# A change to a kernel

A Trainium2 kernel in Tile for eight cores. Each change is traced through the code before it is run; then its result is given, and at the end why.

## The reference

~~~python
import numpy as np
import jax
import jax.numpy as jnp
def _softmax(x, axis=-1):
    return jax.nn.softmax(x, axis=axis)
def _gelu(x):
    return jax.nn.gelu(x, approximate=True)
def _silu(x):
    return jax.nn.silu(x)
def _sigmoid(x):
    return jax.nn.sigmoid(x)
def _layernorm(x, axis=-1, eps=1e-5):
    m = jnp.mean(x, axis=axis, keepdims=True)
    v = jnp.var(x, axis=axis, keepdims=True)
    return (x - m) / jnp.sqrt(v + eps)
def _scatter_add(tgt, idx, src, axis=0):
    return tgt.at[idx].add(src)
def _segment_sum(src, seg, n):
    return jax.ops.segment_sum(src, seg, n)
kernel_name = 'mk_conv_seq_d1_conv_nhwc256_f00ea6'
def setup_float32(seed: int = 0):
    np.random.seed(seed)
    _w = jnp.asarray
    def _rec_inputs():
        import jax
        import jax.numpy as jnp
        _gk = jax.random.key(0)
        x = -0.0003929 + 0.9999 * jax.random.normal(jax.random.fold_in(_gk, 1), (16, 64, 64, 256), jnp.float32)
        return x
    x = _rec_inputs()
    def _L0_conv_setup():
        import jax, jax.numpy as jnp
        import numpy as np
        NUM_HEADS = 8
        KERNEL = 3
        def _arsinh_norm(x, w, b):
            return w * jnp.arcsinh(x) + b
        def _nbr_idx(L, k):
            start = jnp.clip(jnp.arange(L) - k // 2, 0, L - k)
            return start[:, None] + jnp.arange(k)
        def _na2d(x, qkv_w, qkv_b, proj_w, proj_b, num_heads=NUM_HEADS, k=KERNEL):
            B, H, W, C = x.shape
            hd = C // num_heads
            qkv = x @ qkv_w + qkv_b
            q, kk, v = jnp.split(qkv, 3, axis=-1)
            q = q.reshape(B, H, W, num_heads, hd) * hd ** (-0.5)
            kk = kk.reshape(B, H, W, num_heads, hd)
            v = v.reshape(B, H, W, num_heads, hd)
            ri = _nbr_idx(H, k)[:, None, :, None]
            ci = _nbr_idx(W, k)[None, :, None, :]
            nb_k = kk[:, ri, ci].reshape(B, H, W, k * k, num_heads, hd)
            nb_v = v[:, ri, ci].reshape(B, H, W, k * k, num_heads, hd)
            scores = jnp.einsum('bijnd,bijmnd->bijnm', q, nb_k)
            attn = jax.nn.softmax(scores, axis=-1)
            out = jnp.einsum('bijnm,bijmnd->bijnd', attn, nb_v).reshape(B, H, W, C)
            return out @ proj_w + proj_b
        key = jax.random.key(0)
        ks = jax.random.split(key, 8)
        B, H, W, C = (16, 64, 64, 256)
        s = 0.02
        return {'h': jax.random.normal(ks[0], (B, H, W, C), dtype=jnp.float32), 'qkv_w': jax.random.normal(ks[1], (C, 3 * C), dtype=jnp.float32) * s, 'qkv_b': jnp.zeros((3 * C,), jnp.float32), 'proj_w': jax.random.normal(ks[2], (C, C), dtype=jnp.float32) * s, 'proj_b': jnp.zeros((C,), jnp.float32), 'n1_w': jnp.ones((C,), jnp.float32), 'n1_b': jnp.zeros((C,), jnp.float32), 'n2_w': jnp.ones((C,), jnp.float32), 'n2_b': jnp.zeros((C,), jnp.float32), 'mlp_w1': jax.random.normal(ks[3], (C, 2 * C), dtype=jnp.float32) * s, 'mlp_b1': jnp.zeros((2 * C,), jnp.float32), 'mlp_w2': jax.random.normal(ks[4], (2 * C, C), dtype=jnp.float32) * s, 'mlp_b2': jnp.zeros((C,), jnp.float32)}
    _L0_conv_all = _L0_conv_setup()
    _L0_conv_in = {k: v for k, v in _L0_conv_all.items() if k in ('qkv_w', 'qkv_b', 'proj_w', 'proj_b', 'n1_w', 'n1_b', 'n2_w', 'n2_b', 'mlp_w1', 'mlp_b1', 'mlp_w2', 'mlp_b2', )}
    del _L0_conv_all
    return {
        "x": x,
        "L0_conv_qkv_w": _L0_conv_in["qkv_w"],
        "L0_conv_qkv_b": _L0_conv_in["qkv_b"],
        "L0_conv_proj_w": _L0_conv_in["proj_w"],
        "L0_conv_proj_b": _L0_conv_in["proj_b"],
        "L0_conv_n1_w": _L0_conv_in["n1_w"],
        "L0_conv_n1_b": _L0_conv_in["n1_b"],
        "L0_conv_n2_w": _L0_conv_in["n2_w"],
        "L0_conv_n2_b": _L0_conv_in["n2_b"],
        "L0_conv_mlp_w1": _L0_conv_in["mlp_w1"],
        "L0_conv_mlp_b1": _L0_conv_in["mlp_b1"],
        "L0_conv_mlp_w2": _L0_conv_in["mlp_w2"],
        "L0_conv_mlp_b2": _L0_conv_in["mlp_b2"],
    }
def reference_float32(x, L0_conv_qkv_w, L0_conv_qkv_b, L0_conv_proj_w, L0_conv_proj_b, L0_conv_n1_w, L0_conv_n1_b, L0_conv_n2_w, L0_conv_n2_b, L0_conv_mlp_w1, L0_conv_mlp_b1, L0_conv_mlp_w2, L0_conv_mlp_b2):
    import jax
    import jax.numpy as jnp
    def _L0_conv_ref(h, qkv_w, qkv_b, proj_w, proj_b, n1_w, n1_b, n2_w, n2_b, mlp_w1, mlp_b1, mlp_w2, mlp_b2):
        import jax, jax.numpy as jnp
        import numpy as np
        NUM_HEADS = 8
        KERNEL = 3
        def _arsinh_norm(x, w, b):
            return w * jnp.arcsinh(x) + b
        def _nbr_idx(L, k):
            start = jnp.clip(jnp.arange(L) - k // 2, 0, L - k)
            return start[:, None] + jnp.arange(k)
        def _na2d(x, qkv_w, qkv_b, proj_w, proj_b, num_heads=NUM_HEADS, k=KERNEL):
            B, H, W, C = x.shape
            hd = C // num_heads
            qkv = x @ qkv_w + qkv_b
            q, kk, v = jnp.split(qkv, 3, axis=-1)
            q = q.reshape(B, H, W, num_heads, hd) * hd ** (-0.5)
            kk = kk.reshape(B, H, W, num_heads, hd)
            v = v.reshape(B, H, W, num_heads, hd)
            ri = _nbr_idx(H, k)[:, None, :, None]
            ci = _nbr_idx(W, k)[None, :, None, :]
            nb_k = kk[:, ri, ci].reshape(B, H, W, k * k, num_heads, hd)
            nb_v = v[:, ri, ci].reshape(B, H, W, k * k, num_heads, hd)
            scores = jnp.einsum('bijnd,bijmnd->bijnm', q, nb_k)
            attn = jax.nn.softmax(scores, axis=-1)
            out = jnp.einsum('bijnm,bijmnd->bijnd', attn, nb_v).reshape(B, H, W, C)
            return out @ proj_w + proj_b
        h1 = _arsinh_norm(h, n1_w, n1_b)
        h = h + _na2d(h1, qkv_w, qkv_b, proj_w, proj_b)
        h2 = _arsinh_norm(h, n2_w, n2_b)
        ff = jax.nn.gelu(h2 @ mlp_w1 + mlp_b1, approximate=False) @ mlp_w2 + mlp_b2
        return h + ff
    def _gn(v, G=32, eps=1e-5):
        B_, H_, W_, C_ = v.shape
        g = v.reshape(B_, H_, W_, G, C_ // G)
        m = jnp.mean(g, axis=(1, 2, 4), keepdims=True)
        s = jnp.var(g, axis=(1, 2, 4), keepdims=True)
        return ((g - m) / jnp.sqrt(s + eps)).reshape(v.shape)
    def _ln_c(v, eps=1e-6):
        m = jnp.mean(v, axis=-1, keepdims=True)
        s = jnp.var(v, axis=-1, keepdims=True)
        return (v - m) / jnp.sqrt(s + eps)
    def _ln_t(v, eps=1e-5):
        m = jnp.mean(v, axis=-1, keepdims=True)
        s = jnp.var(v, axis=-1, keepdims=True)
        return (v - m) / jnp.sqrt(s + eps)
    def _to_tokens(v):
        B_, H_, W_, C_ = v.shape
        return v.reshape(B_, H_ * W_, C_)
    def _from_tokens(t, like):
        return t.reshape(like.shape)
    x = _L0_conv_ref(x, L0_conv_qkv_w, L0_conv_qkv_b, L0_conv_proj_w, L0_conv_proj_b, L0_conv_n1_w, L0_conv_n1_b, L0_conv_n2_w, L0_conv_n2_b, L0_conv_mlp_w1, L0_conv_mlp_b1, L0_conv_mlp_w2, L0_conv_mlp_b2)
    return x
_drawn_inputs = setup_float32
def setup_float32(seed=0):
    import zlib
    import numpy as np
    out = dict(_drawn_inputs(seed))
    spreads = {'L0_conv_qkv_b': (0.0, 0.1),
     'L0_conv_proj_b': (0.0, 0.1),
     'L0_conv_n1_w': (1.0, 0.6),
     'L0_conv_n1_b': (0.0, 0.779),
     'L0_conv_n2_w': (1.0, 0.6),
     'L0_conv_n2_b': (0.0, 0.8),
     'L0_conv_mlp_b1': (0.0, 0.351),
     'L0_conv_mlp_b2': (0.0, 0.1)}
    factors = {}
    for name, (base, spread) in spreads.items():
        noise = np.random.default_rng([zlib.crc32(name.encode()), seed]).standard_normal(out[name].shape)
        drawn = base * np.exp(spread * noise) if base else spread * noise
        out[name] = jnp.asarray(drawn.astype(out[name].dtype))
    for name, factor in factors.items():
        out[name] = (out[name] * factor).astype(out[name].dtype)
    return out
def setup_inputs():
    return {k: jnp.asarray(v).astype(jnp.bfloat16) for k, v in setup_float32(0).items()}
def reference(**inputs):
    out = reference_float32(**{k: v.astype(jnp.float32) for k, v in inputs.items()})
    return jax.tree.map(lambda v: v.astype(jnp.bfloat16), out)
~~~

## The kernel

This version passes the check below.

~~~python
import numpy as np
import concourse.bass as bass
import concourse.tile as tile
from concourse import mybir
from concourse.libnrt import ArmIdentity
from concourse.kernels.custom_comms.operand import get_peer_info
BF = mybir.dt.bfloat16
F32 = mybir.dt.float32
U16 = mybir.dt.uint16
ACT = mybir.ActivationFunctionType
ALU = mybir.AluOpType
POOL = mybir.EngineType.Pool
SP = mybir.EngineType.SP
NARM = 512
Q0 = [0, 9, 18, 27, 36, 45, 54]
QN = [9, 9, 9, 9, 9, 9, 10]
K0 = [0, 8, 17, 26, 35, 44, 53]
STYPE = [0, 1, 1, 1, 1, 1, 2]
SCALE = 32 ** -0.5
BIG = -30000.0
SAFE = 2.0 ** 60
def input_shard_spec():
    return {"x": (("core_a", "core_b", "hbm"), None, None, None)}
def _rel(s, i):
    return min(max(i - 1, 0), 61) - K0[s]
def _mask_tables():
    left = np.zeros((128, 128), np.float32)
    for r in range(9):
        for a in range(11):
            for b in range(11):
                if not (r <= a <= r + 2):
                    left[r, a * 11 + b] = BIG
                if not (r <= b <= r + 2):
                    left[9 + r, a * 11 + b] = BIG
    offs = {}
    cols = []
    o = 0
    for ty, s in ((0, 0), (1, 1), (2, 6)):
        for blk in range(7):
            offs[(ty, blk)] = o
            for i in range(Q0[s], Q0[s] + QN[s]):
                for j in range(Q0[blk], Q0[blk] + QN[blk]):
                    v = np.zeros(32, np.float32)
                    v[_rel(s, i)] = 1.0
                    v[9 + _rel(blk, j)] = 1.0
                    cols.append(v)
                    o += 1
    right = np.stack(cols, axis=1)
    l4 = np.zeros((128, 128), np.float32)
    r4 = np.zeros((128, o), np.float32)
    for g in range(4):
        l4[32 * g:32 * g + 32] = left[:32]
        r4[32 * g:32 * g + 32] = right
    return l4, r4, offs, o
def kernel(tc, ins, outs):
    nc = tc.nc
    I = {k.replace("L0_conv_", ""): v for k, v in ins.items()}
    x2d = I["x"].rearrange("b h w c -> (b h w) c")
    out2d = outs[0].rearrange("b h w c -> (b h w) c")
    l4, r4, moffs, mtot = _mask_tables()
    l4_d = nc.inline_tensor(l4, name="mask_left")
    r4_d = nc.inline_tensor(r4, name="mask_right")
    eye_d = nc.inline_tensor(np.eye(128, dtype=np.float32), name="eye128")
    log2pa = {}
    for k in range(NARM):
        a = ArmIdentity(k, n=NARM)
        log2pa[(a.node_id_4, a.logical)] = a.pa
    from contextlib import ExitStack
    es = ExitStack()
    with es:
        sb = lambda name, bufs: es.enter_context(tc.sbuf_pool(name=name, bufs=bufs))
        order = ExitStack()
        order.enter_context(tc.manual_schedule(engines={mybir.EngineType.Activation, mybir.EngineType.PE}))
        cp = sb("const", 1)
        xp = sb("xp", 16)
        hp = sb("hp", 1)
        h1p = sb("h1p", 3)
        h2p = sb("h2p", 4)
        qkp = sb("qkp", 2)
        vp = sb("vp", 2)
        dp = es.enter_context(tc.tile_pool(name="dp", bufs=1, space=bass.MemoryType.DRAM))
        pp = sb("pp", 2)
        rp = sb("rp", 2)
        tp = sb("tp", 2)
        up = sb("up", 3)
        gp = sb("gp", 3)
        op = sb("op", 2)
        mp = sb("mp", 1)
        sp = sb("sp", 2)
        psS = es.enter_context(tc.psum_pool(name="psS", bufs=1))
        psO = es.enter_context(tc.psum_pool(name="psO", bufs=1))
        psW = es.enter_context(tc.psum_pool(name="psW", bufs=3))
        xT = [[xp.tile([128, 2, 512], BF, name=f"xT{i}_{j}", tag="xT") for j in range(8)] for i in range(2)]
        def load(img):
            for j in range(8):
                nc.sync.dma_start_transpose(xT[img][j][:], x2d[img * 4096 + j * 512: img * 4096 + (j + 1) * 512, :])
        def const(shape, dt, name):
            return cp.tile(shape, dt, name=name)
        wqkv_raw = gp.tile([128, 2, 768], BF, name="wqkv_raw", tag="G")
        w1_raw = gp.tile([128, 2, 512], BF, name="w1_raw", tag="G")
        wqkv = const([128, 2, 768], BF, "wqkv")
        wp = const([128, 2, 256], BF, "wp")
        w1 = const([128, 2, 512], BF, "w1")
        w2 = const([128, 4, 256], BF, "w2")
        vecs = const([128, 18], BF, "vecs")
        vecf = const([128, 18], F32, "vecf")
        b1c = const([128, 4], BF, "b1c")
        stats = const([128, 152], F32, "stats")
        nstat = [0]
        nc.gpsimd.memset(stats[:], 0.0)
        def stat(p):
            nstat[0] += 1
            return stats[:p, nstat[0] - 1:nstat[0]]
        b2b = const([128, 2, 256], BF, "b2b")
        ident = const([128, 128], BF, "ident")
        ml = const([128, 128], BF, "ml")
        mr = const([128, mtot], BF, "mr")
        ones = const([128, 32], BF, "ones")
        qkb = const([128, 2], F32, "qkb")
        pbe = const([128, 2], F32, "pbe")
        b1e = const([128, 4], F32, "b1e")
        vbb = const([128, 2], BF, "vbb")
        SET = "natural_log_exp_and_others"
        def load(img, js):
            for j in js:
                nc.sync.dma_start_transpose(xT[img][j][:], x2d[img * 4096 + j * 512: img * 4096 + (j + 1) * 512, :])
        nc.scalar.preload_act_table_set(SET)
        with nc.allow_non_contiguous_dma("small vectors"):
            vec = lambda nm, c, n, q: q.dma_start(vecs[:, c:c + n], I[nm].rearrange("(m p) -> p m", p=128))
            load(0, range(2))
            vec("n1_w", 0, 2, nc.scalar)
            nc.sync.dma_start(wqkv_raw[:], I["qkv_w"].rearrange("(k p) m -> p k m", p=128))
            vec("n1_b", 2, 2, nc.scalar)
            vec("qkv_b", 8, 6, nc.scalar)
            load(0, range(2, 4))
            nc.gpsimd.dma_start(ml[:], l4_d[:])
            nc.gpsimd.dma_start(mr[:], r4_d[:])
            load(0, range(4, 8))
            vec("n2_w", 4, 2, nc.gpsimd)
            vec("n2_b", 6, 2, nc.gpsimd)
            vec("proj_b", 14, 2, nc.gpsimd)
            nc.gpsimd.dma_start(ident[:], eye_d[:])
            nc.sync.dma_start(wp[:], I["proj_w"].rearrange("(k p) m -> p k m", p=128))
            nc.sync.dma_start(w1_raw[:], I["mlp_w1"].rearrange("(k p) m -> p k m", p=128))
            nc.sync.dma_start(w2[:], I["mlp_w2"].rearrange("(k p) m -> p k m", p=128))
            nc.sync.dma_start(b1c[:], I["mlp_b1"].rearrange("(m p) -> p m", p=128))
            for t in range(2):
                nc.sync.dma_start(b2b[:, t, :], I["mlp_b2"][:].partition_broadcast(128))
        load(1, range(8))
        nc.vector.memset(ones[:], 1.0)
        def fold0():
            nc.vector.tensor_copy(vecf[:, 0:4], vecs[:, 0:4])
            nc.vector.tensor_copy(vecf[:, 8:14], vecs[:, 8:14])
            for k in range(2):
                nc.vector.tensor_scalar(wqkv[:, k, :], wqkv_raw[:, k, :], vecf[:, k:k + 1], None, op0=ALU.mult)
        def fold_bias(dst, w, m, src, add):
            pb = psW.tile([128, 512], F32, name="pw", tag="w")
            for k in range(2):
                nc.tensor.matmul(pb[:, 0:1], w[:, k, m * 128:(m + 1) * 128], src[k], start=(k == 0), stop=(k == 1))
            nc.vector.tensor_tensor(dst, pb[:, 0:1], add, op=ALU.add)
        def fold1():
            n1b = [vecs[:, 2 + k:3 + k] for k in range(2)]
            for m in range(2):
                fold_bias(qkb[:, m:m + 1], wqkv_raw, m, n1b, vecf[:, 8 + m:9 + m])
            for m in range(2):
                fold_bias(vbb[:, m:m + 1], wqkv_raw, 4 + m, n1b, vecf[:, 12 + m:13 + m])
        def fold2():
            nc.vector.tensor_copy(vecf[:, 4:8], vecs[:, 4:8])
            nc.vector.tensor_copy(vecf[:, 14:16], vecs[:, 14:16])
            for k in range(2):
                nc.vector.tensor_scalar(w1[:, k, :], w1_raw[:, k, :], vecf[:, 4 + k:5 + k], None, op0=ALU.mult)
            for m in range(2):
                fold_bias(pbe[:, m:m + 1], wp, m, [vbb[:, k:k + 1] for k in range(2)], vecf[:, 14 + m:15 + m])
            for m in range(4):
                fold_bias(b1e[:, m:m + 1], w1_raw, m, [vecs[:, 6 + k:7 + k] for k in range(2)], b1c[:, m:m + 1])
        class Asinh:
            def __init__(self, dst, src, before=None, sq=None, mul=None):
                self.dst, self.src, self.before = dst, src, before
                self.sq, self.mul = sq or nc.gpsimd, mul or nc.gpsimd
            def prep(self):
                if self.before:
                    self.before()
                self.u = up.tile([128, 2, 512], F32, name="u", tag="u")
                self.sq.tensor_tensor(self.u[:], self.src[:], self.src[:], op=ALU.mult)
            def ln(self):
                nc.scalar.activation(self.u[:], self.u[:], ACT.Ln, bias=1.0)
            def p1(self):
                self.ln()
                self.root()
            def root(self):
                u, x = self.u, self.src
                nc.scalar.activation(u[:], u[:], ACT.Exp, scale=0.5)
                sg = tp.tile([128, 2, 512], BF, name="sg", tag="sg")
                nc.vector.tensor_scalar(sg[:].bitcast(U16), x[:].bitcast(U16), 0x7FFF, None, op0=ALU.bitwise_and)
                nc.vector.tensor_tensor(u[:], sg[:], u[:], op=ALU.add)
            def p2(self):
                u, x = self.u, self.src
                sg = tp.tile([128, 2, 512], BF, name="sn", tag="sn", bufs=3)
                d = self.dst()
                L = tp.tile([128, 2, 512], BF, name="L", tag="L")
                nc.scalar.activation(L[:], u[:], ACT.Ln)
                nc.vector.tensor_scalar(sg[:].bitcast(U16), x[:].bitcast(U16), 0x8000, 0x3F80, op0=ALU.bitwise_and, op1=ALU.bitwise_or)
                v = lambda t: t[:].rearrange("p k (r c) -> p k r c", c=64)
                self.mul.tensor_tensor(d, v(L), v(sg), op=ALU.mult)
        big = lambda nm: hp.tile([128, 64, 2, 64], BF, name=nm)
        Qi, Ki = big("Qi"), big("Ki")
        H1 = {}
        Vd = [dp.tile([4096, 256], BF, name=f"Vd{i}") for i in range(2)]
        A = [big("A")] * 2
        H2 = {}
        G = {}
        def chunk_out(store, img, j, pool, nm):
            def make():
                store[img, j] = h = pool.tile([128, 2, 512], BF, name=nm, tag=nm)
                return h[:].rearrange("p k (r c) -> p k r c", c=64)
            return make
        def a1(img, j, sq=None, mul=None):
            return Asinh(chunk_out(H1, img, j, h1p, "h1"), xT[img][j], sq=sq, mul=mul)
        def proj(img, j):
            for m in range(2):
                ps = psW.tile([128, 512], F32, name="pw", tag="w")
                for hh in range(2):
                    nc.tensor.matmul(ps[:].rearrange("p (r c) -> p r c", c=64), wp[:, hh, m * 128:(m + 1) * 128],
                                     A[img][:, 8 * j:8 * j + 8, hh, :], start=(hh == 0), stop=(hh == 1))
                xt = xT[img][j]
                nc.vector.scalar_tensor_tensor(xt[:, m, :], ps[:], pbe[:, m:m + 1], xt[:, m, :], op0=ALU.add, op1=ALU.add)
        def a2(img, j, sq=None, mul=None):
            return Asinh(chunk_out(H2, img, j, h2p, "h2"), xT[img][j], before=lambda: proj(img, j), sq=sq, mul=mul)
        def qkv(img, j):
            h = H1[img, j]
            Vst = vp.tile([128, 4, 256], BF, name="Vst", tag="Vst")
            def vproj(i):
                ps = psW.tile([128, 512], F32, name="pw", tag="w")
                for t in range(2):
                    for k in range(2):
                        nc.tensor.matmul(ps[:, t * 256:(t + 1) * 256], h[:, k, (2 * i + t) * 128:(2 * i + t + 1) * 128],
                                         wqkv[:, k, 512:768], start=(k == 0), stop=(k == 1))
                nc.vector.tensor_copy(Vst[:, 2 * i:2 * i + 2, :], ps[:].rearrange("p (t c) -> p t c", t=2))
                if i == 1:
                    nc.sync.dma_start(Vd[img][j * 512:(j + 1) * 512, :].rearrange("(t p) c -> p t c", p=128), Vst[:])
            def proj_to(dst, m, bias):
                ps = psW.tile([128, 512], F32, name="pw", tag="w")
                for k in range(2):
                    nc.tensor.matmul(ps[:], wqkv[:, k, m * 128:(m + 1) * 128], h[:, k, :], start=(k == 0), stop=(k == 1))
                d = dst[:, 8 * j:8 * j + 8, m % 2, :]
                p = ps[:].rearrange("p (r c) -> p r c", c=64)
                if bias:
                    nc.vector.tensor_scalar(d, p, qkb[:, m:m + 1], None, op0=ALU.add)
                else:
                    nc.vector.tensor_copy(d, p)
            return [lambda: vproj(0), lambda: vproj(1), lambda: proj_to(Ki, 2, False), lambda: proj_to(Ki, 3, False),
                    lambda: proj_to(Qi, 0, True), lambda: proj_to(Qi, 1, True)]
        def windows(img, s):
            Kt = qkp.tile([128, 2, 7, 121], BF, name="Kt", tag="K")
            Vt = vp.tile([128, 7, 256], BF, name="Vt", tag="V")
            vd = Vd[img][:].rearrange("(r c) d -> r c d", c=64)
            for b in range(7):
                nc.sync.dma_start(Vt[:121, b, :], vd[K0[s]:K0[s] + 11, K0[b]:K0[b] + 11, :])
            for b in range(7):
                nc.gpsimd.tensor_copy(Kt[:, :, b, :].rearrange("p k (r c) -> p k r c", c=11),
                                      Ki[:, K0[s]:K0[s] + 11, :, K0[b]:K0[b] + 11].rearrange("p r k c -> p k r c"))
            return head_groups(img, s, (Kt, Vt))
        class HG:
            def __init__(self, img, s, blocks, hhs, QKV):
                self.img, self.s, self.blocks, self.hhs = img, s, blocks, hhs
                self.Kt, self.Vt = QKV
                self.nr = QN[s]
                self.offs, o = {}, 0
                for b in blocks:
                    self.offs[b] = o
                    o += self.nr * QN[b]
                self.n = o
                self.shift = None
                self.m = o * len(hhs)
            def at(self, t, hh, g, lo, n):
                o = self.hhs.index(hh) * self.n + lo
                return t[:121, g, o:o + n]
            def check(self, p):
                return {} if self.shift is not None else {"accum_out": stat(p)}
            def true_max(self):
                n, nr, offs = self.n, self.nr, self.offs
                self.shift = mp.tile([128, 256], BF, name="shift", tag="shift")
                ones_row = mp.tile([128, 128], BF, name="ones_row", tag="ones_row")
                nc.vector.memset(ones_row[:], 1.0)
                self.ones_row = ones_row
                for e, hh in enumerate(self.hhs):
                    for b in self.blocks:
                        w = QN[b]
                        nq = nr * w
                        Qp = mp.tile([128, 100], BF, name="Qp", tag="Qp")
                        nc.vector.tensor_copy(Qp[:, :nq].rearrange("p (r c) -> p r c", c=w),
                                              Qi[:, Q0[self.s]:Q0[self.s] + nr, hh, Q0[b]:Q0[b] + w])
                        mo = moffs[(STYPE[self.s], b)]
                        o = e * n + offs[b]
                        for g in range(4):
                            rows = slice(32 * g, 32 * g + 32)
                            ps = psW.tile([128, 512], F32, name="pw", tag="w")
                            nc.tensor.matmul(ps[:nq, :121], mr[32 * g:32 * g + 18, mo:mo + nq], ml[32 * g:32 * g + 18, :121],
                                             start=True, stop=False, tile_position=(32 * g, 0))
                            nc.tensor.matmul(ps[:nq, :121], Qp[rows, :nq], self.Kt[rows, hh, b, :],
                                             start=False, stop=True, tile_position=(32 * g, 0))
                            top = mp.tile([128, 1], F32, name="top", tag="top")
                            nc.vector.tensor_reduce(top[:nq], ps[:nq, :121], axis=mybir.AxisListType.X, op=ALU.max)
                            neg = mp.tile([128, 32], BF, name="neg", tag="neg")
                            nc.vector.tensor_scalar(neg[:nq, :], ones[:nq, :], top[:nq, 0:1], -1.0, op0=ALU.mult, op1=ALU.mult)
                            pt = psW.tile([128, 512], F32, name="pw", tag="w")
                            nc.tensor.matmul(pt[rows, :nq], neg[:nq, :], ident[:nq, :nq], start=True, stop=True, tile_position=(0, 32 * g))
                            nc.vector.tensor_copy(self.shift[rows, o:o + nq], pt[rows, :nq])
            def scores(self):
                n, nr, offs = self.n, self.nr, self.offs
                mo = moffs[(STYPE[self.s], self.blocks[0])]
                self.S = S = psS.tile([128, 4, 512], F32, name="S", tag="S")
                for hh in self.hhs:
                    for g in range(4):
                        nc.tensor.matmul(self.at(S, hh, g, 0, n), ml[32 * g:32 * g + 18, :121], mr[32 * g:32 * g + 18, mo:mo + n],
                                         start=True, stop=False, tile_position=(32 * g, 0))
                    if self.shift is not None:
                        o = self.hhs.index(hh) * n
                        for g in range(4):
                            nc.tensor.matmul(self.at(S, hh, g, 0, n), self.ones_row[32 * g:32 * g + 1, :121],
                                             self.shift[32 * g:32 * g + 1, o:o + n], start=False, stop=False, tile_position=(32 * g, 0))
                    for b in self.blocks:
                        w = QN[b]
                        for g in range(4):
                            nc.tensor.matmul(self.at(S, hh, g, offs[b], nr * w),
                                             self.Kt[32 * g:32 * g + 32, hh, b, :],
                                             Qi[32 * g:32 * g + 32, Q0[self.s]:Q0[self.s] + nr, hh, Q0[b]:Q0[b] + w],
                                             start=False, stop=(b == self.blocks[-1]), tile_position=(32 * g, 0))
            def exp(self):
                self.P = P = pp.tile([128, 4, 243], BF, name="P", tag="P")
                nc.scalar.activation(P[:121, :, :self.m], self.S[:121, :, :self.m], ACT.Exp, scale=SCALE, **self.check(121))
            def pv(self):
                n, nr, offs, P = self.n, self.nr, self.offs, self.P
                self.O = O = psO.tile([128, 512], F32, name="O", tag="O")
                for e, hh in enumerate(self.hhs):
                    for g in range(4):
                        nc.tensor.matmul(O[32 * g:32 * g + 32, 256 + e * n:256 + e * n + n], ones[:121, :32], self.at(P, hh, g, 0, n),
                                         start=True, stop=True, tile_position=(0, 32 * g))
                for e, hh in enumerate(self.hhs):
                    for b in self.blocks:
                        w = QN[b]
                        for g in range(4):
                            nc.tensor.matmul(O[32 * g:32 * g + 32, e * n + offs[b]:e * n + offs[b] + nr * w],
                                             self.Vt[:121, b, hh * 128 + 32 * g:hh * 128 + 32 * g + 32],
                                             self.at(P, hh, g, offs[b], nr * w),
                                             start=True, stop=True, tile_position=(0, 32 * g))
            def norm_ln(self):
                n = self.n * len(self.hhs)
                self.r = rp.tile([128, 256], F32, name="r", tag="r")
                nc.scalar.activation(self.r[:, :n], self.O[:, 256:256 + n], ACT.Ln)
            def norm(self):
                self.norm_ln()
                self.norm_out()
            def norm_out(self):
                n, nr, s, O, r = self.n * len(self.hhs), self.nr, self.s, self.O, self.r
                nc.scalar.activation(r[:, :n], r[:, :n], ACT.Exp, scale=-1.0, **self.check(128))
                rows = A[self.img][:, Q0[s]:Q0[s] + nr]
                b0, w = self.blocks[0], QN[self.blocks[0]]
                if len(self.hhs) == 2:
                    dst = rows[:, :, :, Q0[b0]:Q0[b0] + w].rearrange("p r h c -> p h r c")
                    src = lambda t: t[:, :n].rearrange("p (h r c) -> p h r c", h=2, c=w)
                else:
                    nb = len(self.blocks)
                    dst = rows[:, :, self.hhs[0], Q0[b0]:Q0[b0] + nb * w].rearrange("p r (b c) -> p b r c", c=w)
                    src = lambda t: t[:, :n].rearrange("p (b r c) -> p b r c", b=nb, c=w)
                nc.vector.tensor_tensor(dst, src(O), src(r), op=ALU.mult)
        def head_groups(img, s, QKV):
            step = 3 if QN[s] == 9 else 2
            out = [HG(img, s, list(range(b, b + step)), [hh], QKV) for hh in range(2) for b in range(0, 6, step)]
            return out + [HG(img, s, [6], [0, 1], QKV)]
        def mlp1(img, j):
            g = gp.tile([128, 4, 512], BF, name="G", tag="G")
            h2 = H2[img, j]
            for m in range(4):
                if m == 3:
                    ps = psO.tile([128, 512], F32, name="O", tag="O")
                else:
                    ps = psW.tile([128, 512], F32, name="pw", tag="w")
                for k in range(2):
                    nc.tensor.matmul(ps[:], w1[:, k, m * 128:(m + 1) * 128], h2[:, k, :], start=(k == 0), stop=(k == 1))
                nc.scalar.activation(g[:, m, :], ps[:], ACT.Gelu, bias=b1e[:, m:m + 1])
            G[img, j] = g
        def gelu_batch(chunks):
            nc.scalar.preload_act_table_set("gelu_and_others")
            for img, j in chunks:
                mlp1(img, j)
            nc.scalar.preload_act_table_set(SET)
        opened = []
        OT = {}
        def open_send():
            st = sp.tile([128, 7, 1024], BF, name="st", tag="st")
            cm = tc.collective(replica_groups=[list(range(8))], shared_outs=[st[:]], sems=1, alternate_barrier_sems=True)
            opened.append((cm, cm.__enter__(), st))
        def mlp2(img, j, i):
            if i == 0:
                open_send()
                OT[img, j] = op.tile([128, 1024], BF, name="ot", tag="ot")
            ot = OT[img, j]
            g, xt = G[img, j], xT[img][j]
            ps = psW.tile([128, 512], F32, name="pw", tag="w")
            for t in range(2):
                tt = 2 * i + t
                for k in range(4):
                    nc.tensor.matmul(ps[:, t * 256:(t + 1) * 256], g[:, k, tt::4], w2[:, k, :], start=(k == 0), stop=False)
                for c in range(2):
                    nc.tensor.matmul(ps[:, t * 256 + c * 128:t * 256 + (c + 1) * 128],
                                     xt[:, c, tt::4], ident[:], start=False, stop=(c == 1))
            nc.vector.tensor_tensor(ot[:, i * 512:(i + 1) * 512], ps[:], b2b[:].rearrange("p t c -> p (t c)"), op=ALU.add)
            if i == 1:
                send(img, j * 512, ot)
        def send(img, tok, ot):
            dst = lambda q: out2d[(q * 2 + img) * 4096 + tok:(q * 2 + img) * 4096 + tok + 512, :].rearrange("(p t) c -> p (t c)", t=4)
            cm, cc, st = opened.pop()
            sem = cc.sems[0]
            for arm in tc.SwitchCoreId([POOL, SP], n=NARM):
                r = arm.logical % 8
                base = arm.logical - r
                root = log2pa[(arm.node_id_4, base)]
                if r != 0:
                    pi = get_peer_info(arm.pa, root)
                    cc.remote_dma(st[:, r - 1, :], ot[:], remote_sem=sem, pid=pi.peer_pid,
                                  routing_id=pi.peer_routing_id, dma_engine_mask=pi.peer_dma_mask)
                else:
                    tot = sum(bin(get_peer_info(log2pa[(arm.node_id_4, base + q)], arm.pa).peer_dma_mask).count("1") for q in range(1, 8))
                    cc.wait_entry_barrier(synchronizes=[st[:]])
                    cc.wait_inc(sem, tot, acquire=[st[:]])
                    nc.sync.dma_start(dst(0), ot[:])
                    for q in range(1, 8):
                        nc.sync.dma_start(dst(q), st[:, q - 1, :])
            cm.__exit__(None, None, None)
        V = nc.vector
        au = [a1(0, j, V, V) for j in range(2)] + [a1(0, j) for j in (2, 3)]
        with tc.manual_schedule(engines={mybir.EngineType.DVE}):
            au[0].prep()
            au[0].ln()
            au[1].prep()
            au[0].root()
            au[1].ln()
            au[1].root()
            fold0()
            au[0].p2()
            au[1].p2()
            w0, w1_ = qkv(0, 0), qkv(0, 1)
            fold1()
            for w in w0[2:4] + w1_[2:4] + w0[:2] + w1_[:2] + w0[4:] + w1_[4:]:
                w()
            cur = windows(0, 0)
            cur[0].scores()
        au[2].prep()
        au[2].ln()
        au[2].root()
        au[3].prep()
        au[2].p2()
        parts = {}
        def qkv_part(c, i):
            if i == 0:
                parts[c] = qkv(c // 8, c % 8)
            parts[c][i]()
        plan_a2 = {1 + j: [(0, j)] for j in range(6)}
        plan_a2[7] = [(0, 6), (0, 7)]
        for j in range(6):
            plan_a2[8 + j] = [(1, j)]
        gelu_after = {3: [(0, 0), (0, 1), (0, 2)], 6: [(0, 3), (0, 4), (0, 5)], 7: [(0, 6), (0, 7)],
                      10: [(1, 0), (1, 1), (1, 2)], 12: [(1, 3), (1, 4)]}
        pcs = []
        prev = None
        pend = None
        ahead = a1(0, 4)
        ahead.prep()
        for g in range(14):
            img, s = divmod(g, 7)
            if g == 1:
                fold2()
            after, wq = [], []
            for c in ([2, 3] if g == 0 else [g + 3] if g < 6 else [9, 10] if g == 6 else [g + 4]):
                if c < 16:
                    wq += [lambda c=c, i=i: qkv_part(c, i) for i in range(6)]
            N = len(cur)
            pos = [0, 1, 2, 3, 4] if N == 5 else [0, 1, 2, 4, 6]
            fills = [[] for _ in range(N)]
            mine = [a2(i, j, nc.vector, nc.vector if g in gelu_after or g == 13 else None) for i, j in plan_a2.get(g, [])]
            extra = a1(1, 3) if g == 6 else None
            u1, ahead = ahead, None
            if g == 0:
                fills[0] += [au[3].ln, au[3].root]
                fills[2] += [au[3].p2, u1.ln, u1.root]
                fills[4] += [u1.p2]
                u1 = None
            elif u1:
                fills[pos[0]] += [u1.ln, u1.root]
            if pend:
                fills[pos[1]].append(pend.p2)
            pend = None
            if len(mine) == 2:
                fills[pos[2]] += [mine[0].ln, mine[0].root]
                fills[pos[3]] += [u1.p2, mine[1].ln, mine[1].root]
                fills[pos[4]].append(mine[0].p2)
                pend = mine[1]
            else:
                if u1:
                    fills[pos[2]].append(u1.p2)
                if mine:
                    fills[3] += [mine[0].ln, mine[0].root]
                    pend = mine[0]
                if extra:
                    fills[4] += [extra.ln, extra.root]
                    fills[6] += [extra.p2]
            wslots = [[] for _ in range(N)]
            for i, w in enumerate(wq):
                wslots[[0, 0, 1, 1, 2, 2, 3, 3, 3, 4, 4, 4][i] if g == 0 else [1, 1, 2, 2, 3, 3, 4, 4, 5, 5, 6, 6][i]].append(w)
            quota = -(-len(pcs) // (min([b for b in gelu_after if b >= g], default=13) - g + 1))
            want = min(quota, 4)
            for i in range(N):
                hg = cur[i]
                hg.exp()
                if i == (3 if g == 0 else 5 if g == 6 else 1) and g < 13:
                    after = windows(*divmod(g + 1, 7))
                if i + 1 < N:
                    cur[i + 1].scores()
                elif after:
                    after[0].scores()
                if prev:
                    prev.norm_ln()
                if prev and fills[i]:
                    fills[i].pop(0)()
                if prev:
                    prev.norm_out()
                for f in fills[i]:
                    f()
                for w in wslots[i][:1]:
                    w()
                hg.pv()
                prev = hg
                for w in wslots[i][1:]:
                    w()
                if i <= 1 and len(mine) > i:
                    mine[i].prep()
                for _ in range(i in {0: (), 1: (3,), 2: (0, 3), 3: (0, 1, 3), 4: (1, 2, 3, 4) if N == 7 else (0, 1, 2, 3)}[want]):
                    if pcs and quota > 0:
                        mlp2(*pcs.pop(0))
                        quota -= 1
                if extra and i == 2:
                    extra.prep()
                c = g + 5 if g < 6 else g + 6
                if i == pos[3] and c < 16:
                    ahead = a1(c // 8, c % 8)
                    ahead.prep()
            while pcs and (g == 13 or g in gelu_after):
                mlp2(*pcs.pop(0))
            cur = after
            if g in gelu_after or g == 13:
                prev.norm()
                prev = None
            if g in gelu_after:
                if pend:
                    pend.p2()
                pend = None
                gelu_batch(gelu_after[g])
                pcs += [(im, j, i) for im, j in gelu_after[g] for i in range(2)]
        okm = const([128, 152], F32, "okm")
        okc = const([128, 8], F32, "okc")
        oks = const([128, 8, 8], F32, "oks")
        one = const([128, 1], F32, "one")
        bad = const([1, 8], mybir.dt.int32, "bad")
        def exchange():
            nc.vector.memset(one[:], 1.0)
            nc.vector.tensor_scalar(okm[:], stats[:], SAFE, None, op0=ALU.is_le)
            nc.vector.tensor_reduce(okc[:, 0:1], okm[:], axis=mybir.AxisListType.X, op=ALU.add)
            nc.vector.tensor_copy(okc[:, 1:8], okc[:, 0:1].broadcast_to([128, 7]))
            with tc.collective(replica_groups=[list(range(8))], shared_outs=[oks[:]], sems=1, alternate_barrier_sems=True) as cc:
                inc = cc.remote_dma_broadcast_einops(oks[:], okc[:], remote_sem=cc.sems[0], repeat="R p f -> S p R f")
                cc.wait_inc(cc.sems[0], inc, acquire=[oks[:]])
        def decide():
            ps = psW.tile([128, 512], F32, name="pw", tag="w")
            nc.tensor.matmul(ps[0:1, 0:8], one[:], oks[:, :, 0], start=True, stop=True)
            short = mp.tile([1, 8], F32, name="short", tag="short")
            nc.vector.tensor_scalar(short[:], ps[0:1, 0:8], float(128 * 152), None, op0=ALU.is_lt)
            worst = mp.tile([1, 8], F32, name="worst", tag="worst")
            nc.vector.tensor_reduce(worst[:, 0:1], short[:], axis=mybir.AxisListType.X, op=ALU.max)
            nc.vector.tensor_copy(bad[:, 0:1], worst[:, 0:1])
        V = nc.vector
        tail = [a2(1, 6, V, V), a2(1, 7, V, V)]
        pend.p2()
        tail[0].prep()
        gelu_batch([(1, 5)])
        tail[1].prep()
        mlp2(1, 5, 0)
        mlp2(1, 5, 1)
        tail[0].ln()
        tail[1].ln()
        tail[0].root()
        tail[1].root()
        exchange()
        tail[0].p2()
        tail[1].p2()
        nc.scalar.preload_act_table_set("gelu_and_others")
        mlp1(1, 6)
        mlp2(1, 6, 0)
        mlp1(1, 7)
        mlp2(1, 6, 1)
        mlp2(1, 7, 0)
        mlp2(1, 7, 1)
        decide()
        order.close()
        def redo(img):
            nc.scalar.preload_act_table_set(SET)
            for j in range(8):
                xr = op.tile([128, 1024], BF, name="ot", tag="ot")
                t0 = img * 4096 + j * 512
                nc.sync.dma_start(xr[:].rearrange("p (t c) -> p t c", t=4), x2d[t0:t0 + 512, :].rearrange("(t p) c -> p t c", p=128))
                for k in range(2):
                    ps = psW.tile([128, 512], F32, name="pw", tag="w")
                    for t in range(4):
                        nc.tensor.matmul(ps[:, t * 128:(t + 1) * 128], xr[:, t * 256 + k * 128:t * 256 + (k + 1) * 128], ident[:],
                                         start=True, stop=True)
                    nc.vector.tensor_copy(xT[img][j][:, k, :], ps[:])
                u = a1(img, j)
                u.prep()
                u.p1()
                u.p2()
                for w in qkv(img, j):
                    w()
            for s in range(7):
                for hg in windows(img, s):
                    hg.true_max()
                    hg.scores()
                    hg.exp()
                    hg.pv()
                    hg.norm()
            for j in range(8):
                u = a2(img, j)
                u.prep()
                u.p1()
                u.p2()
                gelu_batch([(img, j)])
                mlp2(img, j, 0)
                mlp2(img, j, 1)
        flag = nc.values_load(bad[0:1, 0:1], min_val=0, max_val=1)
        with tc.If(flag):
            with tc.manual_schedule(engines={mybir.EngineType.Activation}):
                for img in range(2):
                    redo(img)
~~~

## The check

Each version is built for the chip and then run in the instruction-level simulator with its race detector on. The run must end, and the outputs must be finite and agree with the reference within bounds. A version can fail by a data race, a semaphore race, a deadlock, NaN or inf, wrong values, a read of memory that it has not written, or a refusal by the build. The simulator fills memory that was never written with NaN and refuses most reads of bytes that still belong to an earlier tile. Tile gives a tile its slot at its first write; tiles of one tag take their slots in the order in which the code first writes them, while other ready work may be reordered; a deadlock over slots is found when the kernel is built. The race detector takes semaphore waits and drains, with what follows from them, as order. Queue order serves between TensorE's matmuls and transposes, except in the row-tile case below; on another engine it does not order a compute instruction's write after an earlier compute instruction's read, whatever the distance. It also counts as data races, when nothing orders them, two engines on one PSUM bank and 32-partition quadrant, reads included; two matmuls from different row tiles of one tiling mode into one bank and quadrant; and two Pool instructions in which different Q7 cores both read or both write the same 16 partitions, the cores being counted from each operand's start partition. A wait on an engine's compute instruction covers its earlier compute instructions. Most reads of SBUF or PSUM bytes last written under another tensor's name are refused, padding included.

## Change 1, to the kernel above

~~~diff
--- before.py
+++ after.py
@@ -1,3 +1,4 @@
+import math
 import numpy as np
 import concourse.bass as bass
 import concourse.tile as tile
@@ -106,6 +107,8 @@
         vecf = const([128, 18], F32, "vecf")
         b1c = const([128, 4], BF, "b1c")
         stats = const([128, 152], F32, "stats")
+        lift = const([128, 2], F32, "lift")
+        lift = const([128, 2], F32, "lift")
         nstat = [0]
         nc.gpsimd.memset(stats[:], 0.0)
         def stat(p):
@@ -148,6 +151,8 @@
                 nc.sync.dma_start(b2b[:, t, :], I["mlp_b2"][:].partition_broadcast(128))
         load(1, range(8))
         nc.vector.memset(ones[:], 1.0)
+        nc.vector.memset(lift[:, 0:1], -24.0)
+        nc.vector.memset(lift[:, 1:2], -64 * math.log(2.0))
         def fold0():
             nc.vector.tensor_copy(vecf[:, 0:4], vecs[:, 0:4])
             nc.vector.tensor_copy(vecf[:, 8:14], vecs[:, 8:14])
@@ -247,7 +252,7 @@
                 if bias:
                     nc.vector.tensor_scalar(d, p, qkb[:, m:m + 1], None, op0=ALU.add)
                 else:
-                    nc.vector.tensor_copy(d, p)
+                    nc.vector.tensor_scalar(d, p, 60.0, None, op0=ALU.add)
             return [lambda: vproj(0), lambda: vproj(1), lambda: proj_to(Ki, 2, False), lambda: proj_to(Ki, 3, False),
                     lambda: proj_to(Qi, 0, True), lambda: proj_to(Qi, 1, True)]
         def windows(img, s):
@@ -328,7 +333,7 @@
                                              start=False, stop=(b == self.blocks[-1]), tile_position=(32 * g, 0))
             def exp(self):
                 self.P = P = pp.tile([128, 4, 243], BF, name="P", tag="P")
-                nc.scalar.activation(P[:121, :, :self.m], self.S[:121, :, :self.m], ACT.Exp, scale=SCALE, **self.check(121))
+                nc.scalar.activation(P[:121, :, :self.m], self.S[:121, :, :self.m], ACT.Exp, scale=SCALE, bias=lift[:121, 0:1], **self.check(121))
             def pv(self):
                 n, nr, offs, P = self.n, self.nr, self.offs, self.P
                 self.O = O = psO.tile([128, 512], F32, name="O", tag="O")
@@ -347,13 +352,13 @@
             def norm_ln(self):
                 n = self.n * len(self.hhs)
                 self.r = rp.tile([128, 256], F32, name="r", tag="r")
-                nc.scalar.activation(self.r[:, :n], self.O[:, 256:256 + n], ACT.Ln)
+                nc.scalar.activation(self.r[:, :n], self.O[:, 256:256 + n], ACT.Ln, scale=2.0 ** -64)
             def norm(self):
                 self.norm_ln()
                 self.norm_out()
             def norm_out(self):
                 n, nr, s, O, r = self.n * len(self.hhs), self.nr, self.s, self.O, self.r
-                nc.scalar.activation(r[:, :n], r[:, :n], ACT.Exp, scale=-1.0, **self.check(128))
+                nc.scalar.activation(r[:, :n], r[:, :n], ACT.Exp, scale=-1.0, bias=lift[:, 1:2], **self.check(128))
                 rows = A[self.img][:, Q0[s]:Q0[s] + nr]
                 b0, w = self.blocks[0], QN[self.blocks[0]]
                 if len(self.hhs) == 2:
~~~

### Trace

1. The diff, hunk by hunk.
 - `import math`: used for one constant.
 - `lift = const([128, 2], F32, "lift")`, printed twice: two tiles under one name in pool `const` (bufs=1).
 - Two VectorE memsets: `lift[:, 0:1]` = -24.0 and `lift[:, 1:2]` = -64 ln 2 = -44.36.
 - `proj_to` without bias: `Ki` receives K + 60.0 instead of K, in bf16.
 - `exp`: bias `lift[:121, 0:1]`, so P = exp(SCALE·S - 24).
 - `norm_ln`: `scale=2.0 ** -64` before the Ln.
 - `norm_out`: bias `lift[:, 1:2]` in the Exp.
 No semaphore, PSUM tag, loop or shape changes.

2. Does the doubled `lift` block? The Python name is rebound, so the first tile is never written or read. A slot is taken at the first write, so the first tile takes none. The second takes the slot at its memset. The two tiles are 8 bytes each per partition, so space is no question. No wait on the slot can arise.

3. Are the operands legal and written? `lift` is fp32 in SBUF, a `[P, 1]` pointer operand, which the Trainium skill gives as a legal ACTIVATE bias. Columns 0 and 1 are memset over 128 partitions before the group loop; readers take 121 and 128 partitions. Tile tracks both VectorE writes against the ScalarE reads. The `tensor_scalar` reads fp32 PSUM and writes bf16 SBUF with an immediate, as its Qi sibling does with a pointer. Nothing to object to here.

4. Is the algebra kept? With s the sum of P, Ln gives ln s - 44.36. Exp with scale -1 and bias -44.36 gives exp(-ln s + 44.36 - 44.36) = 1/s. The lift of -24 scales numerator and denominator alike. Adding 60 to every K channel adds 60·Σq to each raw score of one query and head, equal over its nine keys, so softmax is unchanged in exact arithmetic. What remains is rounding and range.

5. Rounding of K + 60 in bf16: between 32 and 64 the spacing is 0.25, an error up to 0.125, rms about 0.07. K has a spread near 0.36 (0.02·√256, times the rms of the weighted arcsinh, about 1.1). The score noise is about √32·0.45·0.07/5.66 ≈ 0.03. Attention weights move by some 3%, and after nine-key averaging and `proj_w` the residual moves by a few thousandths against x of spread 1. This alone is not a convincing value fault.

6. Range of the shifted logit. Each q channel has variance about 256·0.0004·0.6·2.05 ≈ 0.13 over tokens. The sum of 32 channels then has a standard deviation near 2.0. `qkb` adds a per-head constant: variance 0.1024·0.61 + 0.01 ≈ 0.07 per channel, 1.5 standard deviation for the sum. The logit shift is 60·5.657⁻¹·Σq = 10.6·Σq, so its spread over tokens is about 21, with head means spread by about 16. The ordinary logits of size 0.1 to 1 are small beside it. The argument of the Exp is therefore roughly -24 ± 21 before the head mean. There are 65536 queries per head and eight heads.

7. The low end. `O[:, 256:256+n]` holds s, and Ln receives s·2⁻⁶⁴. For Σq = -4 (two standard deviations at head mean 0) the exponent is -42 - 24 = -66, and s·2⁻⁶⁴ is about e^(-66 + 2.2 - 44.4) = e^-108. The smallest fp32 subnormal is about e^-103, so the argument is 0. For Σq below about -7.5, P itself is zero for all nine keys and s is 0. The first case takes percents of the queries, thousands per head.

8. What follows from a zero argument? The Trainium skill says that ±0 takes a per-function special result; it does not print the one for Ln, but ln 0 is -∞. `norm_out` then forms Exp(+∞) = +∞ in `r`; the skill gives +Inf→+Inf for exp. `nc.vector.tensor_tensor(dst, src(O), src(r), op=ALU.mult)` multiplies a tiny or zero O by ∞: inf, or NaN where O is 0. That lands in `A`, and `proj` carries it into `xT`.

9. The high end. At Σq = 6.5, about three standard deviations, the exponent is 69 - 24 = 45, above ln 2⁶⁰ = 41.6. The `accum_out` stat there exceeds `SAFE`. Heads with a positive constant reach this often.

10. Does the fallback close it? `okm` = stats ≤ SAFE is 0 for inf and for large sums, so `short` becomes 1, `bad` becomes 1 and `tc.If(flag)` runs `redo` on all eight cores; the counts are exchanged, so the cores agree. In `redo`, x is reloaded into xT, Qi, Ki, Vd and A are rewritten, `true_max` puts `shift` near the negated row maximum, and the Exp argument is near -24. Then s is about 2⁻³³ to 2⁻³¹, the Ln argument about 2⁻⁹⁶, a normal fp32. In the arithmetic the final outputs could be finite and right. The stats count is 148 of 152, and `check` returns `{}` in redo.

11. So the fallback repairs the result only after the first pass has made -∞ in `self.r`, ∞ after the reciprocal, and non-finite values in A, xT and the early sends. The repair comes after `decide()`, at the end of the kernel, and does not keep non-finite values from turning up on the way. Whether the simulator stops at the first such value is not in the printed code; the check counts inf on the way as a failure.

12. Other places. No added instruction changes a bank, a row tile or a semaphore; the ScalarE order is unchanged. `redo`, now executed, uses Tile-tracked tiles, and its matmuls of different row tiles in `true_max` use separate `pw` tiles. No race is visible there.

13. Weighing: the earliest certain event is a zero Ln argument in the first groups, with r non-finite before any flag is read. A pass would need the simulator to tolerate those values and the redo branch to restore everything; the riskiest access there is the Ln of s·2⁻⁶⁴, and only `tc.If(flag)` would close it. The forecast is inf or NaN on the way.

Verdict before the run: it produces NaN or inf (chance of passing: 22 in 100).

### Result

The version produced NaN or inf.

~~~text
concourse.bass_interp.WorkerFailure: Worker process crashed during simulation: 1 (exit code 1), 2 (exit code 1), 3 (exit code 1), 4 (exit code 1), 5 (exit code 1), 6 (exit code 1), 7 (exit code 1), 8 (exit code 1)
Worker 1 raised bass_rust.NonfiniteError: dt.float32@O_421_set+256:[[512, 128], [1, 243]]_acted has 4512 nonfinite elements, 14.506172839506174%
(The other workers' errors are in this exception's `raised`, and on stderr.)
~~~

## Why change 1 failed

Another version passed the same check. Against the failing version (the hunks that bear on the fault; 11 others are left out):

~~~diff
--- before.py
+++ after.py
@@ -143,16 +140,15 @@
             vec("n2_b", 6, 2, nc.gpsimd)
             vec("proj_b", 14, 2, nc.gpsimd)
             nc.gpsimd.dma_start(ident[:], eye_d[:])
-            nc.sync.dma_start(wp[:], I["proj_w"].rearrange("(k p) m -> p k m", p=128))
+            nc.sync.dma_start(wp_raw[:], I["proj_w"].rearrange("(k p) m -> p k m", p=128))
             nc.sync.dma_start(w1_raw[:], I["mlp_w1"].rearrange("(k p) m -> p k m", p=128))
             nc.sync.dma_start(w2[:], I["mlp_w2"].rearrange("(k p) m -> p k m", p=128))
             nc.sync.dma_start(b1c[:], I["mlp_b1"].rearrange("(m p) -> p m", p=128))
             for t in range(2):
                 nc.sync.dma_start(b2b[:, t, :], I["mlp_b2"][:].partition_broadcast(128))
         load(1, range(8))
-        nc.vector.memset(ones[:], 1.0)
-        nc.vector.memset(lift[:, 0:1], -24.0)
-        nc.vector.memset(lift[:, 1:2], -64 * math.log(2.0))
+        nc.vector.memset(ones[:], 2.0 ** -4)
+        nc.vector.memset(lift[:], 0.0)
         def fold0():
             nc.vector.tensor_copy(vecf[:, 0:4], vecs[:, 0:4])
             nc.vector.tensor_copy(vecf[:, 8:14], vecs[:, 8:14])
@@ -252,7 +249,7 @@
                 if bias:
                     nc.vector.tensor_scalar(d, p, qkb[:, m:m + 1], None, op0=ALU.add)
                 else:
-                    nc.vector.tensor_scalar(d, p, 60.0, None, op0=ALU.add)
+                    nc.vector.tensor_copy(d, p)
             return [lambda: vproj(0), lambda: vproj(1), lambda: proj_to(Ki, 2, False), lambda: proj_to(Ki, 3, False),
                     lambda: proj_to(Qi, 0, True), lambda: proj_to(Qi, 1, True)]
         def windows(img, s):
~~~

The message names the Ln result over `O[:, 256:256+n]` with n = 243. It counts 4512 of 128·243 = 31104 elements, or 141 head-query sums times the 32 equal rows that `ones[:121, :32]` makes.

The cause is arithmetic. `nc.vector.tensor_scalar(d, p, 60.0, ...)` adds 60·Σq to every raw score of a query; times SCALE that is 10.6·Σq. `lift` takes off 24 more and `scale=2.0 ** -64` another 44.4. With nine flat keys, Σq = -4 gives ln(s·2⁻⁶⁴) ≈ -108.6, below fp32's smallest subnormal (about -103.3), so Ln meets 0. Overflow would need Σq near 10.6, so -inf is the likely value.

The repair restores `nc.vector.tensor_copy(d, p)` and memsets `lift` to 0.0. It also sets `ones` to 2⁻⁴, which divides s by 16. The hunks shown do not say whether `scale=2.0 ** -64` stays; the kernel that first passed had no such scale. With ordinary scores it would bring the Ln argument only to about 2⁻⁶⁵, a normal fp32, so the range is cured either way.

On a chip nothing printed stops at the value: s < 2⁻⁶⁰ makes r > 2⁶⁰ = `SAFE`, so `accum_out`, `okm` and `bad` send all cores into `redo`, where `true_max` recentres the scores. That path was not run. On a chip only the checker objects, as the code stands.

The trace in hindsight. Steps 6 and 7 decided it: the 10.6·Σq shift, the -24 and the 2⁻⁶⁴ carry the Ln argument to zero. Recounted, -42.4 - 24 + 2.2 - 44.4 is about -108.6, and the statistics count is 2·74 = 148. One number in step 7 is off: it finds P zero below Σq of about -7.5, which is the fp32 limit, but `P` is a bf16 tile whose smallest subnormal is about e^-92.2, so P is zero already below about -6.5; this only strengthens the forecast. The result settles step 11's open point: the simulator stops at the first non-finite activation result, in `norm_ln`, so the inf in `norm_out` of step 8 and the `redo` of steps 10 and 12 were not run. It also shows that the doubled `lift` of step 2 built. The spreads in step 6 are estimates; 14.5% in one group agrees with them. The high end of step 9 is gone in the passing version too.

To carry over. When an offset common to all keys is added before a softmax without a maximum, work out its spread over queries and follow the smallest row sum, with every scale applied to it, down to the Ln; a later fallback does not stop a checker that tests each activation result.
